# A change to a kernel

A Trainium2 kernel in raw Bass. Each change is traced through the code before it is run; then its result is given, and at the end why.

## The inputs

From the reference program:

~~~python
kernel_name = 'mk_lm_tower_d2_tok_ids768_r4_b6f0ea'
~~~

The reference program's inputs, by name, type and shape:

~~~text
x: int32 [32, 128]
L0_tok_wte: float32 [50257, 192]
L0_tok_W_proj: float32 [512, 192]
L0_tok_ln_w: float32 [192]
L0_tok_ln_b: float32 [192]
L0_tok_W_val: float32 [512, 192]
L0_tok_W_out: float32 [192, 512]
L0_tok_trace0: float32 [8, 64, 64]
L0_attn_W_qkv: float32 [192, 576]
L0_attn_b_qkv: float32 [576]
L0_ffn_Ws: float32 [192, 8]
L0_ffn_bs: float32 [8]
L0_ffn_W1: float32 [8, 192, 768]
L0_ffn_b1: float32 [8, 768]
L0_ffn_W2: float32 [8, 768, 192]
L0_ffn_b2: float32 [8, 192]
L1_attn_Wqk: float32 [16, 192, 192]
L1_attn_Wvk: float32 [16, 12, 192]
L1_ffn_w1: float32 [192, 768]
L1_ffn_b1: float32 [768]
L1_ffn_w2: float32 [768, 192]
L1_ffn_b2: float32 [192]
L1_ffn_router_w: float32 [192, 3]
L1_ffn_router_b: float32 [3]
L1_ffn_w_down: float32 [3, 192, 8]
L1_ffn_w_up: float32 [3, 8, 192]
~~~

## The kernel

This version passes the check below. Parts that the changes do not touch are left out, as marked.

~~~python
from contextlib import ExitStack
import numpy as np
import concourse.bass as bass
from concourse import mybir
P = 128
SEQS, S, D = 32, 128, 192
TOK = SEQS * S
DA, DB = 128, D - 128
DB1 = DB + 1
HEADS0, PH = 8, 64
EXPERTS, F0 = 8, 768
FC = F0 // P
TILES = TOK // P + EXPERTS - 1
HEADS, HO = 16, D // 16
PAIRS = HEADS // 2
LOW, RANK = 3, 8
RD = LOW * RANK + LOW
GS = 4
GROUPS = SEQS // GS
GT = GS * S
# ... lines 21 to 27 stand in the diff
ACT = mybir.ActivationFunctionType
X = mybir.AxisListType.X
def wait(eng, sem, count):
    if isinstance(count, int) and count <= 0:
        return
    assert isinstance(count, int) or count.min_val > 0
    eng.wait_ge(sem, count)
def qa_col(q):
    return slice(q, q + 1) if isinstance(q, int) else bass.ds(q, 1)
def live(step, lag, n, first=0):
# ... lines 38 to 47 left out
class Region:
    def __init__(self, tensor, size):
        self.tensor, self.size, self.at = tensor, size, 0
    def again(self, at=0):
        r = Region(self.tensor, self.size)
        r.at = at
        return r
    def take(self, *shape):
        n = int(np.prod(shape))
        assert self.at + n <= self.size, (self.at, n, self.size)
        v = self.tensor[:, self.at:self.at + n]
        self.at += n
        if len(shape) == 1:
            return v
        names = "abcd"[:len(shape)]
        return v.rearrange(f"p ({' '.join(names)}) -> p {' '.join(names)}", **dict(zip(names, shape)))
    def view(self, *shape):
        return self.again().take(*shape)
class Shared:
    pass
# ... lines 68 to 80 stand in the diff
        k.rd = keep.take(SEQS, RD)
        k.up = keep.take(D)
        k.b1 = keep.take(FC)
        k.ident = keep.take(P)
        k.pmax = keep.take(SEQS)
        k.slot = keep.take(SEQS).bitcast(U32)
        k.tile_expert = keep.take(TILES).bitcast(I32)
# ... lines 88 to 97 stand in the diff
        k.paced = k.sem("paced")
        k.started = k.sem("started")
# ... lines 100 to 110 stand in the diff
    tok, tok2 = k.rows.view(SEQS, D), k.H
    w = k.work.again()
    nrm = w.take(4, D + 1)
    st, mv, ve, rs = w.take(4, 6), w.take(4, 2), w.take(4, 1), w.take(4, 1)
    t_ = k.turned.again()
    nta, ntb = t_.take(SEQS, S + 1), t_.take(SEQS, S + 1)
    zeros = k.wide.again().take(D)
    sem = k.sem
# ... lines 119 to 124 left out
    with nc.Block() as block:
        @block.sync
        def _(sp):
            sp.dma_start(k.ids, A["ids"]).then_inc(ids_in, 16)
            sp.dma_start(k.ident, A["ident"]).then_inc(ident_in, 16)
            sp.wait_ge(zeros_set, 1)
            sp.dma_start(k.sorted_x.rearrange("(t p) d -> p t d", p=P),
                         zeros.unsqueeze(1).to_broadcast([P, TILES, D])).then_inc(k.zero_filled, 16)
            for g in range(GROUPS):
                sp.wait_ge(landed, GS * (g + 1))
                sp.dma_start(tok2[0:S - 2, GS * g:GS * (g + 1), :], tok[2:S, GS * g:GS * (g + 1), :]
                             ).then_inc(shift_dma[g % 2], 16)
                sp.wait_ge(shift_dma[g % 2], 16 * (g // 2 + 1))
                sp.sem_inc(shifted, GS)
            sp.wait_ge(k.zero_filled, 16)
        @block.gpsimd
        def _(pool):
# ... lines 142 to 149 left out
            for s in range(SEQS + 1):
                if s + 3 < SEQS:
                    gather(s + 3)
                if s < SEQS:
                    pool.wait_ge(tok_dma[s % 4], 16 * (s // 4 + 1))
                    pool.sem_inc(landed, 1)
                if s >= 1:
# ... lines 157 to 159 left out
                    pool.tensor_tensor(ve[:, r, :], mv[:, r, 1:2], k.eps, ALU.add).then_inc(eps_in, 1)
# ... lines 161 to 189 left out
        def _(pe):
            pe.wait_ge(ident_in, 16)
            pe.wait_ge(preset, 6)
            for t, j, _ in steps(pe, SEQS, 1, 4):
                if live(t, 1, SEQS):
                    r, b = (j - 1) % 4, k.bank[(j - 1) % 2]
                    first, last = isinstance(t, int) and t == 1, isinstance(t, int) and t == SEQS
# ... lines 197 to 206 left out
        def _(act):
            act.wait_ge(preset, 6)
            for t, j, _ in steps(act, SEQS, 0, 4):
                act.wait_ge(turned_in, t + 1)
                act.copy(nta[:, t, 1:S + 1], k.bank[j % 2][:, 0:S]).then_inc(turned_out, 1)
                act.copy(ntb[0:DB1, t, 1:S + 1], k.bank[j % 2][0:DB1, S:2 * S]).then_inc(turned_out, 1)
def fold_trace(nc, k, A):
# ... lines 214 to 224 left out
    bank, sem = k.bank, k.sem
# ... lines 226 to 228 left out
    with nc.Block() as block:
        @block.sync
        def _(sp):
            for dst, src in (
                (wq[:, 0, :], A["wq_t"][0:DA, :]), (wq[0:DB, 1, :], A["wq_t"][DA:D, :]),
                (wk[:, 0, :], A["wk_t"][0:DA, :]), (wk[0:DB, 1, :], A["wk_t"][DA:D, :]),
                (la, A["ln"][0:DA, :]), (lb[0:DB1, :], A["ln"][DA:D + 1, :]),
                (lta, A["ln_t"][0:DA, :]), (ltb[0:DB, :], A["ln_t"][DA:D, :]),
                (wvt[:, 0, :], A["w_val_t"][0:DA, :]), (wvt[0:DB, 1, :], A["w_val_t"][DA:D, :]),
                (wpt[:, 0, :], A["w_proj_t"][0:DA, :]), (wpt[0:DB, 1, :], A["w_proj_t"][DA:D, :]),
                (wp[0:PH, :, :], A["w_proj_h"]), (wo[0:PH, :, :], A["w_out_h"]),
                (t0[0:PH, :], A["trace0_h"]),
            ):
                sp.dma_start(dst, src).then_inc(weights_in, 16)
        ALL = 16 * 15
        @block.tensor
        def _(pe):
            def two(out, lhs, rhs, chunk_b, signal=None):
                pe.matmul(out, lhs[0], rhs[0], start=True, stop=False)
                mm = pe.matmul(out, lhs[1], rhs[1], start=False, stop=True)
# ... lines 249 to 269 left out
            for h in range(HEADS0):
                b = (3, 4, 5, 6)[h // 2]
                mm = pe.matmul(bank[b][0:PH, D * (h % 2):D * (h % 2 + 1)], trace[0:PH, PH * h:PH * (h + 1)],
# ... lines 273 to 276 left out
            for c, (lo, hi) in enumerate(((0, DA), (DA, D))):
                for h in range(HEADS0):
                    mm = pe.matmul(bank[c][0:hi - lo, 0:D], xt[0:PH, h, lo:hi], wo[0:PH, h, :],
# ... lines 280 to 286 left out
        def _(act):
            act.wait_ge(weights_in, ALL)
            act.mul(t0s[0:PH, :], t0[0:PH, :], DECAY).then_inc(decayed, 1)
            for c, n in enumerate((DA, DB1)):
                act.wait_ge(gram_done, c + 1)
                act.mul(k.gram[0:n, c, :], bank[c][0:n, 0:D + 1], float(D) ** -0.5).then_inc(gram_out, 1)
        @block.vector
        def _(dve):
# ... lines 295 to 304 left out
            dve.scalar_tensor_tensor(trace[0:PH, :], bank[2][0:PH, :], UPD, t0s[0:PH, :],
                                     ALU.mult, ALU.add).then_inc(copied, 1)
# ... lines 307 to 317 left out
def attend_linear(nc, k, A):
    t_ = k.turned.again()
    nta, ntb = t_.take(SEQS, S + 1), t_.take(SEQS, S + 1)
    H, e2, bank, sem = k.H, k.rows.view(SEQS, D), k.bank, k.sem
# ... lines 322 to 325 left out
    ea, et = w.take(2, D), w.take(4, 2, S)
# ... lines 327 to 330 left out
    st, mv, ve, rs = (w.take(2, 4, n) for n in (6, 2, 1, 1))
    small_in, ones_set = sem("b_small_in"), sem("b_ones")
# ... lines 333 to 335 left out
    s_in, s_out, o_in, added = sem("s_in"), sem("s_out"), sem("o_in"), sem("b_added")
    t2_in, t2_out, l_in, l_out, stored = sem("t2_in"), sem("t2_out"), sem("l_in"), sem("l_out"), sem("e2_stored")
    with nc.Block() as block:
        @block.sync
        def _(sp):
# ... lines 341 to 344 left out
            ):
                sp.dma_start(dst, src).then_inc(small_in, 16)
            wd = k.wide.again()
            k.w1a, k.w1b = wd.take(EXPERTS, F0), wd.take(EXPERTS, F0)
            k.w2e = wd.take(EXPERTS, FC, D)
            for q in range(0, EXPERTS, 2):
                sp.dma_start(k.w1a[:, q:q + 2, :], A["w1_e"][0:DA, q:q + 2, :]).then_inc(k.experts_in, 16)
# ... lines 352 to 365 stand in the diff
            for t, j, _ in steps(pool, SEQS, 9, 4):
                if live(t, 0, SEQS):
                    wait(pool, mixed, t - 3)
                    pool.tensor_copy(na[:, j, :], nta[:, t, 0:S]).then_inc(moved, 1)
                    pool.tensor_copy(nb[0:DB1, j, :], ntb[0:DB1, t, 0:S]).then_inc(moved, 1)
                for i, lag in ((0, 3), (1, 9)):
                    if live(t, lag, SEQS):
# ... lines 373 to 381 left out
        def _(pe):
            pe.wait_ge(small_in, 16 * 6)
            for t, j, _ in steps(pe, SEQS, 9, 4):
# ... lines 385 to 390 left out
                if live(t, 3, SEQS):
# ... lines 392 to 395 left out
                    pe.transpose(bank[1][0:DB, S:2 * S], ea[:, r, DA:D], k.ident).then_inc(t1_in, 1)
# ... lines 397 to 515 left out
def route(nc, k):
    lg, oh_w = k.logits, k.turned.again()
    before = k.consts[:, 0:P]
# ... lines 519 to 522 left out
    low, ex, eq, hot, one = (w.take(SEQS, EXPERTS) for _ in range(5))
# ... lines 524 to 529 left out
    e2, bank, sem = k.rows.view(SEQS, D), k.bank, k.sem
# ... lines 531 to 534 left out
    with nc.Block() as block:
        @block.vector
        def _(dve):
# ... lines 538 to 571 left out
            dve.tensor_copy(k.slot, slot_f).then_inc(slots_ready, 1)
# ... lines 573 to 577 left out
        def _(act):
            act.wait_ge(did, 4)
            act.activation(ex, low, ACT.Exp).then_inc(exp_done, 1)
        @block.tensor
        def _(pe):
            pe.wait_ge(did, 8)
            flat = one.rearrange("p s e -> p (s e)")
            pe.matmul(bank[0][:, 0:SEQS * EXPERTS], before, flat, start=True, stop=True).then_inc(ranked, 1)
            pe.matmul(bank[1][:, 0:SEQS * EXPERTS], square, flat, start=True, stop=True).then_inc(ranked, 1)
        @block.gpsimd
        def _(pool):
            pool.wait_ge(k.zero_filled, 16)
            pool.wait_ge(slots_ready, 1)
            for s in range(SEQS):
                pool.indirect_dma_start(k.sorted_x, bass.IndirectOffsetOnAxis(k.slot[:, s:s + 1], 0),
                                        e2[:, s, :], None).then_inc(scattered, 16)
            pool.wait_ge(scattered, 16 * SEQS)
def experts(nc, k, A):
    t_ = k.turned.again()
# ... lines 597 to 607 stand in the diff
    bound = dict(min_val=0, max_val=EXPERTS - 1)
    with nc.Block() as block:
        @block.sync
        def _(sp):
            sp.dma_start(b2, A["b2_e"].partition_broadcast(P)).then_inc(b2_in, 16)
            for t, j, b in steps(sp, TILES, 1, 3):
                if live(t, 0, TILES):
# ... lines 615 to 623 stand in the diff
                if live(t, 1, TILES):
                    s, r = t - 1, (j - 1) % 3
                    e = pe.value_load(k.tile_expert[0:1, bass.ds(s, 1)], **bound)
                    pe.wait_ge(t_out, 2 * s + 2)
                    wait(pe, gelued, 2 * s)
                    for q in range(2):
                        o, c = bank[q][:, 0:HALF], slice(HALF * q, HALF * (q + 1))
# ... lines 631 to 633 left out
                if live(t, 2, TILES):
                    s, r = t - 2, (j - 2) % 3
                    for q in range(2):
                        pe.wait_ge(gelued, 2 * s + 1 + q)
                        wait(pe, v_out, 2 * s - 1 + q)
                        for c in range(3):
                            mm = pe.transpose(bank[2 + q][:, P * c:P * (c + 1)],
                                              hg[:, r, HALF * q + P * c:HALF * q + P * (c + 1)], k.ident)
                        mm.then_inc(v_in, 1)
                if live(t, 3, TILES):
# ... lines 644 to 647 left out
                    for c in range(FC):
                        mm = pe.matmul(bank[4][:, 0:D], ht[:, r, c, :], k.w2e[:, e, c, :],
                                       start=(c == 0), stop=(c == FC - 1))
                    mm.then_inc(w_in, 1)
                if live(t, 0, TILES):
# ... lines 653 to 655 left out
                    pe.transpose(bank[5][0:DB, P:2 * P], xr[:, j, DA:D], k.ident).then_inc(t_in, 1)
        @block.scalar
        def _(act):
            act.wait_ge(ones_set, 3)
            for t, j, b in steps(act, TILES, 3, 3):
# ... lines 661 to 667 left out
                if live(t, 0, TILES):
                    act.wait_ge(t_in, t + 1)
                    wait(act, u_in, 2 * t - 4)
                    act.copy(xt[:, j, 0, :], bank[5][:, 0:P]).then_inc(t_out, 1)
                    act.copy(xt[0:DB, j, 1, :], bank[5][0:DB, P:2 * P]).then_inc(t_out, 1)
                if live(t, 3, TILES):
                    s = t - 3
                    act.wait_ge(y_ready, s + 1)
                    act.dma_start(k.sorted_y[bass.ds(s * P, P), :], yr[:, j, :]).then_inc(y_dma[j], 16)
            for j in range(3):
                act.wait_ge(y_dma[j], 16 * (TILES // 3))
        @block.vector
        def _(dve):
            for r in range(3):
                dve.memset(xt[DB:DB1, r, 1, :], 1.0).then_inc(ones_set, 1)
            dve.wait_ge(b2_in, 16)
            for t, j, b in steps(dve, TILES, 3, 3):
# ... lines 685 to 692 left out
                if live(t, 3, TILES):
                    s = t - 3
                    e = dve.value_load(k.tile_expert[0:1, bass.ds(s, 1)], **bound)
                    dve.wait_ge(w_in, s + 1)
                    wait(dve, y_dma[j], 16 * (b - 1))
# ... lines 698 to 891 stand in the diff
            dve.memset(vz[:, 1, :], 0.0).then_inc(vz_set, 1)
            for r in range(2):
# ... lines 894 to 991 stand in the diff
    g3 = w.take(SEQS, LOW * RANK)
    low, ex, pr, keep, kp, comb = (w.take(SEQS, LOW) for _ in range(6))
    mx, sm, inv, c1, c2, den, dinv = (w.take(SEQS) for _ in range(7))
    AR = LOW * RANK + 1
# ... lines 996 to 1003 left out
    with nc.Block() as block:
# ... lines 1005 to 1053 left out
        def _(act):
            act.wait_ge(did, 2)
            act.activation(ex, low, ACT.Exp).then_inc(exped, 1)
            act.activation(g3, k.rd[:, :, 0:LOW * RANK], ACT.Gelu).then_inc(gelued3, 1)
            for g in groups(act):
                for f in range(FC):
                    act.wait_ge(u_in, FC * g + f + 1)
                    wait(act, o_in, GS * g)
                    act.activation(ht[:, f, :], bank[f % 3][:, :], ACT.Gelu, bias=k.b1[:, f:f + 1]
                                   ).then_inc(gelued, 1)
        @block.tensor
        def _(pe):
            for g in groups(pe):
                e4 = k.e4_all[:, bass.ds(g * GS, GS), :, :]
                for f in range(FC):
# ... lines 1069 to 1073 left out
                    if f == 4:
                        pe.wait_ge(al_in, g + 1)
                        wait(pe, al_out, g)
                        for j in range(GS):
                            mm = pe.transpose(bank[3][0:AR, S * j:S * (j + 1)], al4[:, j, :], k.ident)
                        mm.then_inc(al_t, 1)
                pe.wait_ge(al_out, g + 1)
                for j in range(GS):
# ... lines 1082 to 1085 left out
                    for f in range(FC):
                        pe.wait_ge(gelued, FC * g + f + 1)
                        mm = pe.matmul(o, ht[:, f, c], k.w2[:, f, :], start=False, stop=(f == FC - 1))
                    mm.then_inc(o_in, 1)
        @block.sync
        def _(sp):
            for g in groups(sp):
                for j in range(GS):
                    sp.wait_ge(summed, GS * g + j + 1)
                    sp.dma_start(out[bass.ds((GS * g + j) * S, S), :], ob[:, j, :]).then_inc(stored[j], 16)
            for j in range(GS):
                sp.wait_ge(stored[j], 16 * GROUPS)
def kernel(**inputs):
# ... lines 1099 to 1104 left out
    rd = np.zeros((D + 1, RD), np.float32)
# ... lines 1106 to 1108 left out
    wz = np.zeros((D, PAIRS, 3 * P), np.float32)
# ... lines 1110 to 1114 left out
    lag = place[None, :] - place[:, None]
# ... lines 1116 to 1119 left out
    arrays = {
# ... lines 1121 to 1128 left out
        "ln_t": np.concatenate([np.diag(ln_w), ln_b[:, None]], axis=1),
        "w_val_t": x["L0_tok_W_val"].T, "w_proj_t": x["L0_tok_W_proj"].T,
        "w_proj_h": x["L0_tok_W_proj"].reshape(HEADS0, PH, D).transpose(1, 0, 2),
        "w_out_h": x["L0_tok_W_out"].T.reshape(HEADS0, PH, D).transpose(1, 0, 2),
        "trace0_h": x["L0_tok_trace0"].transpose(1, 0, 2).reshape(PH, HEADS0 * PH),
        "ws_aug": np.concatenate([x["L0_ffn_Ws"], x["L0_ffn_bs"][None]]),
# ... lines 1135 to 1141 stand in the diff
        "up_aug": np.concatenate([x["L1_ffn_w_up"].reshape(LOW * RANK, D), x["L1_ffn_b2"][None]]),
    }
    nc = bacc.Bacc("TRN2", target_bir_lowering=False, num_devices=1)
    sent, args = {}, {}
    for name, a in arrays.items():
        a = np.ascontiguousarray(a)
# ... lines 1148 to 1153 left out
~~~

## The check

Each version is built for the chip and then run in the instruction-level simulator with its race detector on. The run must end, and the outputs must be finite and agree with the reference within bounds. A version can fail by a data race, a semaphore race, a deadlock, NaN or inf, wrong values, a read of memory that it has not written, or a refusal by the build. The simulator fills memory that was never written with NaN and refuses most reads of bytes that still belong to an earlier tile.

## Change 1, to the kernel above

~~~diff
--- before.py
+++ after.py
@@ -21,7 +21,11 @@
 EPS = 1e-5
 DECAY, LR = 0.99, 0.1
 ALPHA = 0.99
+HG, HP = 2, PAIRS // 2
+HT = HG * S
+WZ = PAIRS * 3 * P + D
 F32 = mybir.dt.float32
+F32R = mybir.dt.float32r
 I32 = mybir.dt.int32
 U32 = mybir.dt.uint32
 ALU = mybir.AluOpType
@@ -68,13 +72,13 @@
 def tower(nc, A, out):
     with ExitStack() as ctx:
         k = Shared()
+        k.ctx = ctx
         k.sem = lambda name: ctx.enter_context(nc.semaphore(name))
         def region(name, size):
             return Region(ctx.enter_context(nc.sbuf_tensor(name, [P, size], F32)), size)
         k.bank = [ctx.enter_context(nc.psum_tensor(f"bank{i}", [P, 512], F32)) for i in range(8)]
-        keep = region("keep", 10700)
+        keep = region("keep", 10316)
         k.H = keep.take(SEQS, D)
-        k.wvk = keep.take(2, D)
         k.w1 = keep.take(2, F0)
         k.w2 = keep.take(FC, D)
         k.rdw = keep.take(2, RD)
@@ -88,10 +92,7 @@
         k.ids = keep.take(SEQS).bitcast(I32)
         k.half_neg = keep.take(1)
         k.eps = keep.take(1)
-        k.wide = region("wide", 2 * EXPERTS * F0 + EXPERTS * FC * D)
-        k.rows = region("rows", SEQS * D)
         k.turned = region("turned", 2 * SEQS * (S + 1))
-        k.work = region("work", 6350)
         k.sorted_x = nc.dram_tensor("sorted_x", (TILES * P, D), F32, kind="Internal").ap()
         k.sorted_y = nc.dram_tensor("sorted_y", (TILES * P, D), F32, kind="Internal").ap()
         k.zero_filled = k.sem("zero_filled")
@@ -100,11 +101,23 @@
         k.late_in = k.sem("late_in")
         k.experts_in = k.sem("experts_in")
         k.wz_in = k.sem("wz_in")
-        embed(nc, k, A)
-        fold_trace(nc, k, A)
-        attend_linear(nc, k, A)
-        route(nc, k)
-        experts(nc, k, A)
+        with ExitStack() as left:
+            k.wide = Region(left.enter_context(nc.sbuf_tensor(
+                "wide", [P, 2 * EXPERTS * F0 + EXPERTS * FC * D], F32)), 2 * EXPERTS * F0 + EXPERTS * FC * D)
+            with ExitStack() as right:
+                k.rows = Region(right.enter_context(nc.sbuf_tensor("rows", [P, SEQS * D], F32, side="right")),
+                                SEQS * D)
+                k.work = Region(right.enter_context(nc.sbuf_tensor("work", [P, 6350], F32, side="right")), 6350)
+                embed(nc, k, A)
+                fold_trace(nc, k, A)
+                attend_linear(nc, k, A)
+                route(nc, k)
+            k.wz = ctx.enter_context(nc.sbuf_tensor("wz_high_and_b", [P, 2, WZ], F32R, side="right"))
+            k.raw_a = ctx.enter_context(nc.sbuf_tensor("wz_a", [P, WZ], F32, side="right"))
+            with nc.sbuf_tensor("wz_b", [P, WZ], F32, side="right") as k.raw_b:
+                pass
+            k.wz_low = ctx.enter_context(nc.sbuf_tensor("wz_low", [P, WZ], F32R, side="right"))
+            experts(nc, k, A)
         attend(nc, k, A)
         feed_forward(nc, k, out)
 def embed(nc, k, A):
@@ -352,14 +365,13 @@
                 sp.dma_start(k.w1b[0:DB1, q:q + 2, :], A["w1_e"][DA:D + 1, q:q + 2, :]).then_inc(k.experts_in, 16)
                 sp.dma_start(k.w2e[:, q:q + 2, :, :], A["w2_e"][:, q:q + 2, :, :]).then_inc(k.experts_in, 16)
             for dst, src in (
-                (k.wvk[:, 0, :], A["wvk_t"][0:DA, :]), (k.wvk[0:DB, 1, :], A["wvk_t"][DA:D, :]),
                 (k.w1[:, 0, :], A["w1_l"][0:DA, :]), (k.w1[0:DB, 1, :], A["w1_l"][DA:D, :]),
                 (k.w2, A["w2_l"]), (k.b1, A["b1_l"]), (k.up[0:LOW * RANK + 1, :], A["up_aug"]),
                 (k.rdw[:, 0, :], A["rd_aug"][0:DA, :]), (k.rdw[0:DB1, 1, :], A["rd_aug"][DA:D + 1, :]),
             ):
                 sp.dma_start(dst, src).then_inc(k.late_in, 16)
             sp.wait_ge(k.experts_in, 16 * 12)
-            sp.wait_ge(k.late_in, 16 * 9)
+            sp.wait_ge(k.late_in, 16 * 7)
         @block.gpsimd
         def _(pool):
             pool.wait_ge(ones_set, 6)
@@ -597,11 +609,10 @@
     xr, xt = t_.take(3, D), t_.take(3, 2, P)
     hg, ht, yr = t_.take(3, F0), t_.take(3, FC, P), t_.take(3, D)
     b2 = t_.take(EXPERTS, D)
-    k.wz = k.rows.view(2, PAIRS, 3 * P)
     bank, sem = k.bank, k.sem
     x_dma = [sem(f"x_dma{i}") for i in range(3)]
     y_dma = [sem(f"y_dma{i}") for i in range(3)]
-    b2_in, ones_set = sem("b2_in"), sem("c_ones")
+    b2_in, ones_set, split = sem("b2_in"), sem("c_ones"), sem("c_split")
     t_in, t_out, u_in, gelued = sem("c_t_in"), sem("c_t_out"), sem("c_u_in"), sem("c_gelued")
     v_in, v_out, w_in, y_ready = sem("c_v_in"), sem("c_v_out"), sem("c_w_in"), sem("c_y_ready")
     HALF = F0 // 2
@@ -615,9 +626,19 @@
                     wait(sp, t_in, t - 2)
                     sp.dma_start(xr[:, j, :], k.sorted_x[bass.ds(t * P, P), :]).then_inc(x_dma[j], 16)
                 if isinstance(t, int) and t == 2:
-                    sp.dma_start(k.wz[:, 0, :, :], A["wz"][0:DA]).then_inc(k.wz_in, 16)
-                    sp.dma_start(k.wz[0:DB, 1, :, :], A["wz"][DA:D]).then_inc(k.wz_in, 16)
-            sp.wait_ge(k.wz_in, 32)
+                    sp.dma_start(k.raw_a[:, :], A["wz"][0:DA]).then_inc(k.wz_in, 16)
+                    sp.dma_start(k.raw_b[0:DB, :], A["wz"][DA:D]).then_inc(k.wz_in, 16)
+                    sp.dma_start(k.raw_b[DB:P, :], A["wz"][DA:D]).then_inc(k.wz_in, 16)
+        @block.gpsimd
+        def _(pool):
+            pool.wait_ge(k.wz_in, 48)
+            pool.tensor_copy(k.wz[:, 0, :], k.raw_a[:, :]).then_inc(split, 1)
+            pool.tensor_copy(k.wz[:, 1, :], k.raw_b[:, :]).then_inc(split, 1)
+            pool.wait_ge(split, 2)
+            pool.tensor_tensor(k.wz[DB:P, 1, :], k.raw_b[DB:P, :], k.wz[DB:P, 1, :], ALU.subtract
+                               ).then_inc(split, 1)
+            pool.wait_ge(split, 3)
+            pool.tensor_tensor(k.wz_low[:, :], k.raw_a[:, :], k.wz[:, 0, :], ALU.subtract).then_inc(split, 1)
         @block.tensor
         def _(pe):
             for t, j, b in steps(pe, TILES, 3, 3):
@@ -698,194 +719,213 @@
                     dve.tensor_tensor(yr[:, j, :], bank[4][:, 0:D], b2[:, e, :], ALU.add).then_inc(y_ready, 1)
 def attend(nc, k, A):
     H, bank, sem = k.H, k.bank, k.sem
-    wz = k.wz
-    w = k.wide.again()
-    z = [(w.take(2 * GS, GT), w.take(GS, GT)) for _ in range(2)]
-    cur, ahead = w.take(2, GT), w.take(2, GT)
-    probs = w.take(2, 2 * GS, S)
+    wz, wz_low = k.wz, k.wz_low
+    VALUES = slice(PAIRS * 3 * P, WZ)
+    et = k.ctx.enter_context(nc.sbuf_tensor("tokens_turned", [P, 2, 4, HT], F32R))
+    AH, BH, AL, BL = range(4)
+    z = [k.ctx.enter_context(nc.sbuf_tensor(f"z{h}", [P, 3, 2, HP, HT], F32R)) for h in range(2)]
+    k.free = Region(k.ctx.enter_context(nc.sbuf_tensor("d_free", [P, 7200], F32)), 7200)
+    w = k.free
+    raw = Region(k.raw_a, WZ)
+    probs = raw.take(2, 2 * HP, S)
+    vk = raw.take(4, D)
     vz = w.take(2, 876)
-    vk, e3 = w.take(GS, D), w.take(2, 2 * P)
+    e3, e3s = w.take(2, 2 * P), w.take(2, 2, 2 * P)
     e4, e4t = w.take(2, D), w.take(2, 2, S)
-    neg, sums, rec = w.take(2, 2 * GS), w.take(2, 2 * GS), w.take(2, 2 * GS)
+    neg, sums, rec = w.take(2, 2 * HP), w.take(2, 2 * HP), w.take(2, 2 * HP)
     st, mv, ve, rs = (w.take(2, 4, n) for n in (6, 2, 1, 1))
     k.e4_all = k.turned.again().take(SEQS, 2, S)
     y = k.turned.again(2112).take(SEQS, D)
-    y_dma = [sem(f"yg_dma{i}") for i in range(GROUPS)]
+    YG = 4
+    y_dma = [sem(f"yg_dma{i}") for i in range(SEQS // YG)]
     vz_set, ones_set = sem("vz_set"), sem("d_ones")
     hy, ln3 = sem("d_hy"), [sem("d3_" + n) for n in ("stats", "aggr", "eps", "rstd", "normed")]
     ln4 = [sem("d4_" + n) for n in ("stats", "aggr", "eps", "rstd", "normed")]
-    t3_in, t3_out, cur_in, vk_in, vk_out = (sem("d_" + n) for n in ("t3_in", "t3_out", "cur_in", "vk_in", "vk_out"))
+    split, t3_in, t3_out, vk_in, vk_out = (sem("d_" + n) for n in ("split", "t3_in", "t3_out", "vk_in", "vk_out"))
     z_in = [sem(f"z_in{c}") for c in range(3)]
+    high_out = [sem(f"z_high_out{c}") for c in range(3)]
     z_out = [sem(f"z_out{c}") for c in range(3)]
     s_in = [sem(f"d_s_in{c}") for c in range(2)]
     maxed = [sem(f"d_maxed{c}") for c in range(2)]
     exped = [sem(f"d_exped{c}") for c in range(2)]
     recip, vz_out, pv_in, added = sem("d_recip"), sem("d_vz_out"), sem("d_pv_in"), sem("d_added")
     t4_in, t4_out, e4_kept, r_in, r_out = (sem("d_" + n) for n in ("t4_in", "t4_out", "e4_kept", "r_in", "r_out"))
-    C = 2 * GS
-    LEAD = 10
+    C = 8
+    LEAD = 6
     N = SEQS * 2
     def substeps(eng):
         for n in range(-LEAD, C):
             yield n // C, n % C
-        with eng.Fori(1, GROUPS - 2, 1) as g:
+        with eng.Fori(1, N // C - 1, 1) as g:
             for c in range(C):
                 yield g, c
-        for n in range(C * (GROUPS - 2), N + 5):
+        for n in range(N - C, N + 5):
             yield n // C, n % C
     def on(n, lo=0, hi=N):
         return not isinstance(n, int) or lo <= n < hi
+    def seq_at(g, at):
+        if at % 4 >= HG:
+            return None, None
+        i = HG * (at // 4) + at % 4
+        q = 4 * g + i
+        return (q, i % 4) if on(q, 0, SEQS) else (None, None)
     def seq_ahead(g, c, lag):
-        c -= lag
-        if c >= C - 2:
-            return GS * (g + 2) + c - (C - 2), (c - (C - 2)) % 4
-        if -2 <= c < 0:
-            return GS * (g + 1) + c + 2, c + 2
-        if 0 <= c < 2:
-            return GS * (g + 1) + c + 2, c + 2
-        return None, None
+        return seq_at(g, c - lag + 6)
     def seq_behind(g, c, lag):
-        c -= lag
-        if c >= GS:
-            return GS * g + c - GS, c - GS
-        if -GS <= c < 0:
-            return GS * (g - 1) + c + GS, c + GS
-        return None, None
-    def seqs_on(q):
-        return q is not None and on(q, 0, SEQS)
+        return seq_at(g, c - lag - 2)
     with nc.Block() as block:
         @block.gpsimd
         def _(pool):
             def gather(q):
                 pool.indirect_dma_start(y[:, q, :], None, k.sorted_y,
                                         bass.IndirectOffsetOnAxis(k.slot[:, q:q + 1], 0)
-                                        ).then_inc(y_dma[q // GS], 16)
+                                        ).then_inc(y_dma[q // YG], 16)
             pool.sem_inc(e4_kept, 2)
-            for q in range(GS):
+            for q in range(YG):
                 gather(q)
-            asked = GS
+            asked = YG
             for g, c in substeps(pool):
                 n = C * g + c
                 for q, r, (stats, aggr, eps_in, rstd, normed), i in (
                         (*seq_ahead(g, c, 0), ln3, 0), (*seq_behind(g, c, 1), ln4, 1)):
-                    if seqs_on(q):
+                    if q is not None:
                         pool.wait_ge(aggr, q + 1)
                         pool.tensor_tensor(ve[:, i, r, :], mv[:, i, r, 1:2], k.eps, ALU.add
                                            ).then_inc(eps_in, 1)
                         pool.wait_ge(eps_in, q + 1)
                         pool.tensor_tensor(rs[:, i, r, :], ve[:, i, r, :], k.half_neg, ALU.pow
                                            ).then_inc(rstd, 1)
+                q, r = seq_ahead(g, c, 1)
+                if q is not None:
+                    pool.wait_ge(ln3[4], q + 1)
+                    wait(pool, t3_in, q - 1)
+                    pool.tensor_copy(e3s[:, r % 2, 0, :].bitcast(F32R), e3[:, r % 2, :]).then_inc(split, 1)
+                    pool.wait_ge(split, 2 * q + 1)
+                    pool.tensor_tensor(e3s[:, r % 2, 1, :], e3[:, r % 2, :], e3s[:, r % 2, 0, :], ALU.subtract
+                                       ).then_inc(split, 1)
                 while isinstance(n, int) and asked < SEQS and asked < 2 * (n + LEAD) + 6:
                     gather(asked)
                     asked += 1
                 q, r = seq_behind(g, c, 3)
-                if seqs_on(q):
+                if q is not None:
                     pool.wait_ge(t4_out, 2 * q + 2)
-                    if isinstance(n, int):
-                        wait(pool, ln3[0], min(SEQS, q + 9))
                     pool.tensor_copy(k.e4_all[:, q, 0, :], e4t[:, r % 2, 0, :]).then_inc(e4_kept, 1)
                     pool.tensor_copy(k.e4_all[0:DB, q, 1, :], e4t[0:DB, r % 2, 1, :]).then_inc(e4_kept, 1)
         @block.tensor
         def _(pe):
             pe.wait_ge(vz_set, 2)
             for g, c in substeps(pe):
-                n, half, j = C * g + c, c // GS, c % GS
-                par = c % 2
+                n, half, j = C * g + c, (c // HG) % 2, c % HG
+                par, slot = c % 2, c // 4
                 cols = slice(S * j, S * (j + 1))
                 if on(n):
                     for i in range(3):
-                        pe.wait_ge(z_out[i], n - j + GS)
-                    pe.wait_ge(cur_in, GS * g + j + 1)
-                    za, zc = z[half]
+                        pe.wait_ge(z_out[i], n - j + HG)
+                    e, zz = et[:, slot], z[half]
                     for odd in range(2):
-                        o = bank[odd][:, :].rearrange("p (a b) -> p a b", a=GS)
+                        o = bank[odd][:, :].rearrange("p (a b) -> p a b", a=HP)
                         rows = slice(DB * odd, DB * (odd + 1))
+                        high, low, b = (zz[:, i, odd, :, cols] for i in range(3))
                         wait(pe, exped[odd], n)
-                        pe.matmul(o, cur[:, 0, cols], za[:, odd::2, cols], start=True, stop=False)
-                        pe.matmul(o, cur[rows, 1, cols], zc[rows, :, cols], start=False, stop=True
+                        pe.matmul(o, e[:, AH, cols], high, start=True, stop=False)
+                        pe.matmul(o, e[:, AL, cols], high, start=False, stop=False)
+                        pe.matmul(o, e[:, AH, cols], low, start=False, stop=False)
+                        pe.matmul(o, e[:, BH, cols], b, start=False, stop=False)
+                        pe.matmul(o, e[rows, BL, cols], zz[rows, 2, odd, :, cols], start=False, stop=True
                                   ).then_inc(s_in[odd], 1)
+                if on(n, -HG, N - HG):
+                    src = et[:, (slot + half) % 2]
+                    wait(pe, t3_out, 4 * g + HG * (slot + half + 1))
+                    for i in (2, 0, 1):
+                        wait(pe, z_out[i], n + HG)
+                        for pp in range(2):
+                            m = 3 * P * (HP * (1 - half) + 2 * j + pp) + P * i
+                            m = slice(m, m + P)
+                            o = bank[2 + i][:, HT * pp:HT * (pp + 1)]
+                            pe.matmul(o, wz[:, 0, m], src[:, AH, :], start=True, stop=False)
+                            pe.matmul(o, wz[:, 0, m], src[:, AL, :], start=False, stop=False)
+                            pe.matmul(o, wz_low[:, m], src[:, AH, :], start=False, stop=False)
+                            pe.matmul(o, wz[:, 1, m], src[:, BH, :], start=False, stop=False)
+                            mm = pe.matmul(o, wz[0:DB, 1, m], src[0:DB, BL, :], start=False, stop=True)
+                        mm.then_inc(z_in[i], 1)
                 if on(n - 1):
                     pe.wait_ge(vz_out, 2 * n)
                     for odd in range(2):
                         pe.wait_ge(exped[odd], n)
                     wait(pe, added, n - 1)
-                    for i in range(2 * GS):
+                    for i in range(2 * HP):
                         mm = pe.matmul(bank[5][:, 0:96], probs[:, 1 - par, i, :], vz[:, 1 - par, 96 * i:96 * i + 96],
-                                       start=(i == 0), stop=(i == 2 * GS - 1))
+                                       start=(i == 0), stop=(i == 2 * HP - 1))
                     mm.then_inc(pv_in, 1)
                 q, r = seq_behind(g, c, 4)
-                if seqs_on(q):
+                if q is not None:
                     pe.wait_ge(t4_out, 2 * q + 2)
                     pe.matmul(bank[7][:, 256:256 + RD], e4t[:, r % 2, 0, :], k.rdw[:, 0, :],
                               start=True, stop=False)
                     pe.matmul(bank[7][:, 256:256 + RD], e4t[0:DB1, r % 2, 1, :], k.rdw[0:DB1, 1, :],
                               start=False, stop=True).then_inc(r_in, 1)
-                q1 = GS * (g + 1) + j
-                if half == 0 and on(q1, 0, SEQS):
-                    pe.wait_ge(ln3[4], q1 + 1)
-                    wait(pe, t3_out, q1)
-                    wait(pe, vk_out, GS * g + GS)
-                    pe.transpose(bank[6][:, 0:S], e3[:, j % 2, 0:P], k.ident)
-                    pe.transpose(bank[6][:, S:2 * S], e3[:, j % 2, P:2 * P], k.ident).then_inc(t3_in, 1)
+                q, r = seq_ahead(g, c, 2)
+                if q is not None:
+                    pe.wait_ge(split, 2 * q + 2)
+                    wait(pe, t3_out, q)
+                    for i in range(4):
+                        mm = pe.transpose(bank[6][:, S * i:S * (i + 1)],
+                                          e3s[:, r % 2, i // 2, P * (i % 2):P * (i % 2) + P], k.ident)
+                    mm.then_inc(t3_in, 1)
                 q, r = seq_behind(g, c, 3)
-                if seqs_on(q):
+                if q is not None:
                     pe.wait_ge(ln4[4], q + 1)
                     wait(pe, r_out, q)
                     pe.transpose(bank[7][:, 0:S], e4[:, r % 2, 0:DA], k.ident)
                     pe.transpose(bank[7][0:DB, S:2 * S], e4[:, r % 2, DA:D], k.ident).then_inc(t4_in, 1)
-                if on(n, -GS, N - GS):
-                    src = ahead if half else cur
-                    if half:
-                        pe.wait_ge(t3_out, GS * (g + 2))
-                    else:
-                        pe.wait_ge(cur_in, GS * (g + 1))
-                    if isinstance(n, int) and n == -GS:
-                        pe.wait_ge(k.wz_in, 32)
-                    pair = GS * (1 - half) + j
-                    for i in range(3):
-                        wait(pe, z_out[i], n + GS)
-                        m = slice(P * i, P * (i + 1))
-                        pe.matmul(bank[2 + i][:, :], wz[:, 0, pair, m], src[:, 0, :], start=True, stop=False)
-                        pe.matmul(bank[2 + i][:, :], wz[0:DB, 1, pair, m], src[0:DB, 1, :],
-                                  start=False, stop=True).then_inc(z_in[i], 1)
-                if half == 1 and on(q1, 0, SEQS):
-                    pe.wait_ge(cur_in, q1 + 1)
-                    wait(pe, vk_out, q1)
-                    pe.matmul(bank[6][:, 256:256 + D], cur[:, 0, cols], k.wvk[:, 0, :], start=True, stop=False)
-                    pe.matmul(bank[6][:, 256:256 + D], cur[0:DB, 1, cols], k.wvk[0:DB, 1, :],
-                              start=False, stop=True).then_inc(vk_in, 1)
+                q, r = seq_ahead(g, c, 4)
+                if q is not None:
+                    e, cc = et[:, r // HG], slice(S * (r % HG), S * (r % HG + 1))
+                    o = bank[5][:, 96:96 + D]
+                    wait(pe, vk_out, q)
+                    pe.matmul(o, e[:, AH, cc], wz[:, 0, VALUES], start=True, stop=False)
+                    pe.matmul(o, e[:, AL, cc], wz[:, 0, VALUES], start=False, stop=False)
+                    pe.matmul(o, e[:, AH, cc], wz_low[:, VALUES], start=False, stop=False)
+                    pe.matmul(o, e[:, BH, cc], wz[:, 1, VALUES], start=False, stop=False)
+                    pe.matmul(o, e[0:DB, BL, cc], wz[0:DB, 1, VALUES], start=False, stop=True).then_inc(vk_in, 1)
         @block.scalar
         def _(act):
             act.wait_ge(ones_set, 2)
             for g, c in substeps(act):
-                n, half, j = C * g + c, c // GS, c % GS
+                n, half, j = C * g + c, (c // HG) % 2, c % HG
                 par = c % 2
                 if on(n):
                     for odd in range(2):
                         act.wait_ge(maxed[odd], n + 1)
                         wait(act, pv_in, n - 1)
-                        for i in range(GS):
-                            a = GS * odd + i
+                        for i in range(HP):
+                            a = HP * odd + i
                             ins = act.activation(probs[:, par, a, :], bank[odd][:, S * i:S * (i + 1)], ACT.Exp,
                                                  bias=neg[:, par, a:a + 1], accum_out=sums[:, par, a:a + 1])
                         ins.then_inc(exped[odd], 1)
-                q1 = GS * (g + 1) + j
-                if half == 0 and on(q1, 0, SEQS):
-                    act.wait_ge(t3_in, q1 + 1)
-                    wait(act, z_in[2], C * g + GS)
-                    wait(act, cur_in, GS * (g + 1))
-                    act.copy(ahead[:, :, S * j:S * (j + 1)],
-                             bank[6][:, 0:2 * S].rearrange("p (a b) -> p a b", a=2)).then_inc(t3_out, 1)
+                if on(n, -HG, N - HG):
+                    zz, two = z[1 - half], slice(2 * j, 2 * j + 2)
+                    for i in (2, 0, 1):
+                        act.wait_ge(z_in[i], n + HG + 1)
+                        wait(act, s_in[1], n - j)
+                        b = bank[2 + i][:, :].rearrange("p (a b) -> p a b", a=2)
+                        if i < 2:
+                            act.copy(zz[:, 0, i, two, :], b).then_inc(high_out[i], 1)
+                        else:
+                            act.copy(zz[0:DB, 2, 0, two, :], b[0:DB]).then_inc(high_out[i], 1)
+                            act.copy(zz[DB:P, 2, 1, two, :], b[DB:P]).then_inc(high_out[i], 1)
+                q, r = seq_ahead(g, c, 2)
+                if q is not None:
+                    act.wait_ge(t3_in, q + 1)
+                    wait(act, s_in[1], n - j)
+                    act.copy(et[:, r // HG, :, S * j:S * (j + 1)],
+                             bank[6][:, :].rearrange("p (a b) -> p a b", a=4)).then_inc(t3_out, 1)
                 q, r = seq_behind(g, c, 3)
-                if seqs_on(q):
+                if q is not None:
                     act.wait_ge(t4_in, q + 1)
                     wait(act, e4_kept, 2 * q)
                     act.copy(e4t[:, r % 2, 0, :], bank[7][:, 0:S]).then_inc(t4_out, 1)
                     act.copy(e4t[0:DB, r % 2, 1, :], bank[7][0:DB, S:2 * S]).then_inc(t4_out, 1)
-                if on(n, -GS, N - GS):
-                    act.wait_ge(z_in[1], n + GS + 1)
-                    wait(act, s_in[1], n - j)
-                    act.copy(z[1 - half][0][:, 2 * j + 1, :], bank[3][:, :]).then_inc(z_out[1], 1)
         @block.vector
         def _(dve):
             dve.memset(vz[:, 0, :], 0.0).then_inc(vz_set, 1)
@@ -894,98 +934,99 @@
                 dve.memset(e4t[DB:DB1, r, 1, :], 1.0).then_inc(ones_set, 1)
             dve.wait_ge(vz_set, 2)
             for g, c in substeps(dve):
-                n, half, j = C * g + c, c // GS, c % GS
+                n, half, j = C * g + c, (c // HG) % 2, c % HG
                 par = c % 2
-                q1 = GS * (g + 1) + j
                 if on(n):
                     for odd in range(2):
                         dve.wait_ge(s_in[odd], n + 1)
-                        dve.tensor_reduce(neg[:, par, GS * odd:GS * (odd + 1)],
-                                          bank[odd][:, :].rearrange("p (a b) -> p a b", a=GS),
+                        dve.tensor_reduce(neg[:, par, HP * odd:HP * (odd + 1)],
+                                          bank[odd][:, :].rearrange("p (a b) -> p a b", a=HP),
                                           X, ALU.max, negate=True).then_inc(maxed[odd], 1)
                 q, r = seq_ahead(g, c, 1)
-                if seqs_on(q):
+                if q is not None:
                     dve.wait_ge(ln3[3], q + 1)
-                    wait(dve, t3_in, q - 1)
+                    wait(dve, split, 2 * q - 2)
                     dve.tensor_scalar(e3[:, r % 2, 0:D], H[:, q, :], mv[:, 0, r, 0:1], rs[:, 0, r, :],
                                       ALU.subtract, ALU.mult)
                     dve.tensor_scalar(e3[:, r % 2, D:2 * P], H[:, q, DA:D], mv[:, 0, r, 0:1], rs[:, 0, r, :],
                                       ALU.subtract, ALU.mult).then_inc(ln3[4], 1)
                 q, r = seq_behind(g, c, 2)
-                if seqs_on(q):
+                if q is not None:
                     dve.wait_ge(ln4[3], q + 1)
                     wait(dve, t4_in, q - 1)
                     dve.tensor_scalar(e4[:, r % 2, :], H[:, q, :], mv[:, 1, r, 0:1], rs[:, 1, r, :],
                                       ALU.subtract, ALU.mult).then_inc(ln4[4], 1)
-                if on(n - 1):
-                    dve.wait_ge(pv_in, n)
-                    last = GS * g + (c - 1) % GS if c else GS * g - 1
-                    hcols = slice(96 * (((c - 1) % C) // GS), 96 * (((c - 1) % C) // GS) + 96)
-                    dve.tensor_tensor(H[:, last, hcols], H[:, last, hcols], bank[5][:, 0:96], ALU.add
-                                      ).then_inc(added, 1)
-                q, r = seq_behind(g, c, 4)
-                if seqs_on(q):
-                    dve.wait_ge(r_in, q + 1)
-                    dve.tensor_copy(k.rd[:, q, :], bank[7][:, 256:256 + RD]).then_inc(r_out, 1)
                 qa, ra = seq_ahead(g, c, 0)
-                if seqs_on(qa):
+                if qa is not None:
                     if isinstance(qa, int):
-                        dve.wait_ge(y_dma[qa // GS], 16 * GS)
+                        dve.wait_ge(y_dma[qa // YG], 16 * YG)
                     dve.scalar_tensor_tensor(H[:, qa, :], y[:, qa, :], k.pmax[:, qa_col(qa)], H[:, qa, :],
                                              ALU.mult, ALU.add).then_inc(hy, 1)
-                if half == 1 and on(q1, 0, SEQS):
-                    dve.wait_ge(t3_out, q1 + 1)
-                    if on(n):
-                        dve.wait_ge(s_in[1], n + 1)
-                    wait(dve, z_in[2], C * g + C)
-                    dve.tensor_copy(cur[:, :, S * j:S * (j + 1)], ahead[:, :, S * j:S * (j + 1)]
-                                    ).then_inc(cur_in, 1)
-                if on(n, -GS, N - GS):
-                    dve.wait_ge(z_in[0], n + GS + 1)
-                    wait(dve, s_in[1], n - j)
-                    dve.tensor_copy(z[1 - half][0][:, 2 * j, :], bank[2][:, :]).then_inc(z_out[0], 1)
-                if seqs_on(qa):
-                    dve.wait_ge(hy, qa + 1)
-                    dve.sem_inc(k.paced)
-                    dve.bn_stats(st[:, 0, ra, :], H[:, qa, :]).then_inc(ln3[0], 1)
-                qb, rb = seq_behind(g, c, 1)
-                if seqs_on(qb):
-                    dve.wait_ge(added, n)
-                    dve.sem_inc(k.paced)
-                    dve.bn_stats(st[:, 1, rb, :], H[:, qb, :]).then_inc(ln4[0], 1)
                 if on(n):
                     for odd in range(2):
                         dve.wait_ge(exped[odd], n + 1)
                     dve.reciprocal(rec[:, par, :], sums[:, par, :]).then_inc(recip, 1)
+                if on(n, -HG, N - HG):
+                    zz, two = z[1 - half], slice(2 * j, 2 * j + 2)
+                    for i in (2, 0, 1):
+                        b = bank[2 + i][:, :].rearrange("p (a b) -> p a b", a=2)
+                        if i < 2:
+                            dve.wait_ge(high_out[i], n + HG + 1)
+                            dve.tensor_tensor(zz[:, 1, i, two, :], b, zz[:, 0, i, two, :], ALU.subtract
+                                              ).then_inc(z_out[i], 1)
+                        else:
+                            dve.wait_ge(high_out[i], 2 * (n + HG + 1))
+                            dve.tensor_tensor(zz[DB:P, 2, 0, two, :], b[0:DB], zz[0:DB, 2, 0, two, :],
+                                              ALU.subtract)
+                            dve.tensor_tensor(zz[0:DB, 2, 1, two, :], b[DB:P], zz[DB:P, 2, 1, two, :],
+                                              ALU.subtract).then_inc(z_out[i], 1)
+                if qa is not None:
+                    dve.wait_ge(hy, qa + 1)
+                    dve.sem_inc(k.paced)
+                    dve.bn_stats(st[:, 0, ra, :], H[:, qa, :]).then_inc(ln3[0], 1)
+                if on(n):
+                    q = 4 * g + HG * (c // 4) + j
+                    dve.wait_ge(recip, n + 1)
+                    wait(dve, vk_out, q + 1)
+                    wait(dve, pv_in, n - 1)
+                    for odd in range(2):
+                        at = (HP * odd) * 96 + HO * odd
+                        o = vz[:, par, at:at + 480].rearrange("p (a b) -> p a b", a=HP)[:, :, 0:HO]
+                        v = vk[:, HG * (c // 4) + j, 96 * half:96 * half + 96].rearrange("p (a b) -> p a b", a=HP)
+                        dve.tensor_tensor(o, v[:, :, HO * odd:HO * (odd + 1)],
+                                          rec[:, par, HP * odd:HP * (odd + 1)].unsqueeze(2).to_broadcast(
+                                              [P, HP, HO]), ALU.mult).then_inc(vz_out, 1)
+                q, r = seq_ahead(g, c, 4)
+                if q is not None:
+                    dve.wait_ge(vk_in, q + 1)
+                    dve.tensor_copy(vk[:, r, :], bank[5][:, 96:96 + D]).then_inc(vk_out, 1)
+                if on(n - 1):
+                    dve.wait_ge(pv_in, n)
+                    before = c - 1
+                    last = 4 * g + HG * (before // 4) + before % HG
+                    hcols = 96 * ((before // HG) % 2)
+                    dve.tensor_tensor(H[:, last, hcols:hcols + 96], H[:, last, hcols:hcols + 96],
+                                      bank[5][:, 0:96], ALU.add).then_inc(added, 1)
+                q, r = seq_behind(g, c, 4)
+                if q is not None:
+                    dve.wait_ge(r_in, q + 1)
+                    dve.tensor_copy(k.rd[:, q, :], bank[7][:, 256:256 + RD]).then_inc(r_out, 1)
+                qb, rb = seq_behind(g, c, 1)
+                if qb is not None:
+                    dve.wait_ge(added, n)
+                    dve.sem_inc(k.paced)
+                    dve.bn_stats(st[:, 1, rb, :], H[:, qb, :]).then_inc(ln4[0], 1)
                 for q, r, i, lns in ((qa, ra, 0, ln3), (qb, rb, 1, ln4)):
-                    if seqs_on(q):
+                    if q is not None:
                         dve.wait_ge(lns[0], q + 1)
                         dve.sem_inc(k.paced)
                         dve.bn_aggr(mv[:, i, r, :], st[:, i, r, :]).then_inc(lns[1], 1)
-                if on(n):
-                    dve.wait_ge(recip, n + 1)
-                    wait(dve, vk_out, GS * g + j + 1)
-                    wait(dve, pv_in, n - 1)
-                    for odd in range(2):
-                        at = (GS * odd) * 96 + HO * odd
-                        o = vz[:, par, at:at + 480].rearrange("p (a b) -> p a b", a=GS)[:, :, 0:HO]
-                        v = vk[:, j, 96 * half:96 * half + 96].rearrange("p (a b) -> p a b", a=GS)
-                        dve.tensor_tensor(o, v[:, :, HO * odd:HO * (odd + 1)],
-                                          rec[:, par, GS * odd:GS * (odd + 1)].unsqueeze(2).to_broadcast(
-                                              [P, GS, HO]), ALU.mult).then_inc(vz_out, 1)
-                if on(n, -GS, N - GS):
-                    dve.wait_ge(z_in[2], n + GS + 1)
-                    dve.tensor_copy(z[1 - half][1][:, j, :], bank[4][:, :]).then_inc(z_out[2], 1)
-                if half == 1 and on(q1, 0, SEQS):
-                    dve.wait_ge(vk_in, q1 + 1)
-                    wait(dve, vz_out, 2 * n + 2)
-                    dve.tensor_copy(vk[:, j, :], bank[6][:, 256:256 + D]).then_inc(vk_out, 1)
                 if isinstance(n, int) and n == C - 1:
-                    for i in range(GROUPS):
-                        dve.wait_ge(y_dma[i], 16 * GS)
+                    for i in range(SEQS // YG):
+                        dve.wait_ge(y_dma[i], 16 * YG)
 def feed_forward(nc, k, out):
     H, bank, sem = k.H, k.bank, k.sem
-    w = k.wide.again()
+    w = k.free.again()
     ht, ob = w.take(FC, GT), w.take(GS, D)
     al = w.take(SEQS, LOW * RANK + 1)
     al4, at = w.take(GS, LOW * RANK + 1), w.take(GT)
@@ -1135,7 +1176,7 @@
         "w1_e": np.concatenate([x["L0_ffn_W1"].transpose(1, 0, 2), x["L0_ffn_b1"][None]]),
         "w2_e": x["L0_ffn_W2"].reshape(EXPERTS, FC, P, D).transpose(2, 0, 1, 3),
         "b2_e": x["L0_ffn_b2"],
-        "wz": wz, "wvk_t": x["L1_attn_Wvk"].reshape(D, D).T,
+        "wz": np.concatenate([wz.reshape(D, PAIRS * 3 * P), x["L1_attn_Wvk"].reshape(D, D).T], axis=1),
         "w1_l": x["L1_ffn_w1"], "b1_l": x["L1_ffn_b1"].reshape(FC, P).T,
         "w2_l": x["L1_ffn_w2"].reshape(FC, P, D).transpose(1, 0, 2),
         "rd_aug": rd,
~~~

### Trace

1. Hunks in diff order.
 - Constants: HG=2, HP=4, HT=256, WZ=8*3*128+192=3264, F32R.
 - `tower`: `keep` shrinks to 10316 and loses `wvk`. `wide`, `rows` and `work` become scoped. `wz`, `raw_a`, `raw_b` and `wz_low` are allocated on the right side.
 - `attend_linear`: two DMAs dropped, `late_in` waits for 7.
 - `experts`: raw loads go to `raw_a`/`raw_b`, `wz_in` reaches 48, and a gpsimd block splits into high and low with `c_split`.
 - `attend`: rewritten with pairs of sequences, `et`, `z`, `e3s`, banks 0-7, and new semaphores `split` and `high_out`. `cur`/`ahead` are gone. Value products move from bank 6 to bank 5, and the order of the DVE and PE pieces changes.
 - `feed_forward` takes `k.free`. The host concatenates Wvk into `wz`.

2. Space. `keep` takes 6144+1536+1152+54+864+192+6+128+32+32+39+32+2=10213 words, under 10316. In bytes: keep 41264, turned 33024, wide 86016, rows 24576, work 25400; total 210280. During `experts`: 41264+33024+86016+26112+13056+13056=212528. During `attend`, wide (86016) gives way to et 8192 + z 49152 + free 28800 = 86144, so 212656. The Trainium skill's SBUF page gives about 208 KiB usable, 212992 bytes. The printed regions fit, with about 170 bytes to spare.

3. Does `wz_low` clobber `raw_b`, whose bytes it takes? The last reader of `raw_b` is the third pool instruction, and `pool.wait_ge(split, 3)` stands before the write of `wz_low`. The DMAs are complete by `wait_ge(k.wz_in, 48)`, three times 16. Closed.

4. Loop indices. `seq_at` gives q only where `at % 4 < 2`. With `seq_ahead(g,c,0)`, at=c+6: n=-6 (g=-1,c=2) gives at=8, q=0; n=-5 gives q=1; n=-2 and -1 give 2 and 3; n=2 and 3 give 4 and 5. The Fori runs g=1..6, so q reaches 4*6+7=31. The epilogue starts at n=56; ahead values are then 32 or more and are dropped until lagged ones remain. Indices are in range.

5. `z` buffers. At n=-2 (half=1, j=0, slot=1), `src = et[:, (1+1)%2]` is slot 0, and `t3_out` must be -4+2*3=2, which q=0 and q=1 supply at n=-4 and -3. At n=0 the scores wait `z_out >= 2`, given by steps -2 and -1. ACT overwrites `z[1-half]` after `wait(act, s_in[1], n - j)`; the previous reader was step n-j-1, whose increment makes the count n-j. The DVE low parts follow `high_out`. No fault there.

6. `et` reuse. q=4 is copied at n=4 into slot 0 after `s_in[1] >= 4`, so step 3's scores are done, and the `z` and value products of that slot came earlier on PE. Pool's `e3s` waits `t3_in >= q-1`, and DVE's `e3` waits `split >= 2q-2`. Both match the two-deep buffers.

7. Bank 5 now holds PV (columns 0:96) and values (96:288). Does DVE read one part while PE writes the other? On steps with values, DVE copies `vk` after `vk_in` and then reads PV; the next PV waits `added`. Reads and writes stay apart, but this forces DVE to wait for PE's last piece of the step before anything below it.

8. That wait needs testing against PE's order. PE in one step runs: scores, z, PV, `r` (behind, lag 4), t3, t4 (behind, lag 3), values (ahead, lag 4). DVE in one step runs: ..., `dve.wait_ge(vk_in, q + 1)` and its copy, then `added`, then `dve.wait_ge(r_in, q + 1)` and the copy that increments `r_out`. t4 has `wait(pe, r_out, q)`. Do the three pieces meet in one step?

9. Residues. Lag 3 behind: at=c-5, active for c in {1,2,5,6}. Lag 4 behind: at=c-6, active for {2,3,6,7}. Lag 4 ahead: at=c+2, active for {2,3,6,7}. They meet at c=2 and c=6.

10. First meeting, n=6 (g=0, c=6). Behind lag 4: at=0, q=0, so PE issues the first `r`. Behind lag 3: at=1, q=1, so t4 does `wait(pe, r_out, 1)`. That integer is positive, so a wait is emitted. Ahead lag 4: at=8, q=4, so the values come after t4 on PE.
 - `r_out` starts at 0. Its only printed increment is the DVE copy of `k.rd`, and its first is for q=0 at n=6.
 - DVE at n=6 first reaches `dve.wait_ge(vk_in, 5)`. The value products were q=0 at n=-2, q=1 at n=-1, q=2 at n=2, q=3 at n=3, so `vk_in` stands at 4; the fifth is PE's q=4 at n=6, behind t4.
 - PE therefore waits for `r_out >= 1`, which DVE gives only after `vk_in >= 5`, which PE gives only after t4. This is a cycle.

11. Does an escape exist? At n=5 t4 is for q=0 and its count 0 returns without a wait, so the loop does arrive at n=6. No initial `sem_inc` on `r_out` is printed; `pool.sem_inc(e4_kept, 2)` seeds another semaphore. Both queues execute in program order, and a wait blocks the instructions after it. The old code put the DVE `r` copy ahead of its late `vk` copy, so there the `r` copy did not stand behind the value wait.

12. Reach before n=6. `ln4[4] >= 2` for q=1 comes from DVE at n=5 (at=c-4=1). Y gathers: q=4 at n=2 needs `y_dma[1]`=64, and pool has asked for 20 by the end of n=1. PV at n=6 needs `vz_out` 12, produced through DVE step 5. Nothing else printed blocks earlier.

13. Remaining places. `feed_forward`'s printed takes sum to 6820, under 7200. `y` against `e4_all`: q overwrites at most row q of `y`, already consumed. F32R matmul operands are all written as F32R (`et`, `z`, `wz`, `wz_low`); the Trainium skill does not say what a builder would require there.

14. Weighing: the only fault found is the PE/DVE cycle at n=6 in `attend`, certain on every schedule because both orders are program orders. The tight space and the F32R operands remain smaller risks of a build refusal. The forecast is that the run stops in a deadlock.

Verdict before the run: it deadlocks (chance of passing: 4 in 100).

### Result

The version deadlocked.

~~~text
DeadlockException: Deadlock detected!
simulate(): machine quiescent with 24 timeline(s) still parked — deadlock:
  core 0 I-4765: parked on SemWait { wait: SyncWait { sync_type: semaphore, id: 194, ant_name: Some("d3_aggr"), wait_mode: sem_ge_imm, wait_value: Some(7), wait_reg: None }, receive_overhead_ns: 35 }
  core 0 I-5558: parked on SemWait { wait: SyncWait { sync_type: semaphore, id: 231, ant_name: Some("d_r_out"), wait_mode: sem_ge_imm, wait_value: Some(1), wait_reg: None }, receive_overhead_ns: 29 }
  core 0 I-6972: parked on SemWait { wait: SyncWait { sync_type: semaphore, id: 227, ant_name: Some("d_t4_in"), wait_mode: sem_ge_imm, wait_value: Some(2), wait_reg: None }, receive_overhead_ns: 4 }
[cut]
~~~

## Trying a fix

Step 10 found it. The second printed line parks on `d_r_out` at 1, the wait of t4 for q=1 at n=6. `d3_aggr` at 7 is Pool's for q=6 in that step, and `d_t4_in` at 2 is ACT's; both only follow. The message is cut after three waits. DVE's `r` copy must precede its `vk` wait; `added` must stay behind it for bank 5.

~~~diff
--- before.py
+++ after.py
@@ -997,4 +997,8 @@
                                           rec[:, par, HP * odd:HP * (odd + 1)].unsqueeze(2).to_broadcast(
                                               [P, HP, HO]), ALU.mult).then_inc(vz_out, 1)
+                q, r = seq_behind(g, c, 4)
+                if q is not None:
+                    dve.wait_ge(r_in, q + 1)
+                    dve.tensor_copy(k.rd[:, q, :], bank[7][:, 256:256 + RD]).then_inc(r_out, 1)
                 q, r = seq_ahead(g, c, 4)
                 if q is not None:
@@ -1008,8 +1012,4 @@
                     dve.tensor_tensor(H[:, last, hcols:hcols + 96], H[:, last, hcols:hcols + 96],
                                       bank[5][:, 0:96], ALU.add).then_inc(added, 1)
-                q, r = seq_behind(g, c, 4)
-                if q is not None:
-                    dve.wait_ge(r_in, q + 1)
-                    dve.tensor_copy(k.rd[:, q, :], bank[7][:, 256:256 + RD]).then_inc(r_out, 1)
                 qb, rb = seq_behind(g, c, 1)
                 if qb is not None:
~~~

PE issues `r` before t4 and the value products, so DVE can raise `r_out` without needing `vk_in`. Then t4, the values, the `vk` copy and `added` follow in turn. Bank 5 keeps its protection, since DVE still reads PV only after `vk_in`. No count and no space total changes. The remaining risk is a fault after n=6 that the deadlock hid, in the steady loop, the epilogue or the F32R precision; the recounted buffers and lags show none. Chance of passing: 86 in 100.

The patched version passed the check.

The run bears out that the second printed wait is one side of the cycle; the other side, DVE's wait on `vk_in`, is read from the code, since the message is cut. Nothing hidden by the deadlock fails the check; it was not run on a chip. The patch cures the cycle. It adds no effective order, since PE issues `r` before the values, and gives up no part of the change. "DVE's `r` copy must precede" is too strong: moving PE's value products ahead of t4, after `r`, would break the cycle too.

## Why change 1 failed

The deciding rule is in the code: each engine's stream runs in order, and a wait holds back everything behind it, so two streams with opposite orders of supply and need cannot proceed. Before the change DVE's `vk` copy stood near the end of its step, so it did not stand ahead of the `rd` copy. The Trainium skill's overview says engines synchronise only through semaphores, so a chip would hang too (not run).

The trace in hindsight. Step 10 decided it, with step 9 finding the residues where the pieces meet and step 8 the two orders. Step 7 names the bank 5 protection that the patched version keeps. Step 12 is borne out, since the run reached n=6. The runs settle two doubts of step 14: the space and the F32R operands did not stop the build, and the patched version passed. Step 11 rested on no printed seed of `r_out`, which the parked wait for 1 confirms. The trace named no second fault, and none showed.

To carry over. When pieces of a software pipeline are reordered on two engines, list for each residue of the step which pieces run together, and check that the waits close no cycle, in which each engine waits ahead of the instruction that the other's wait needs. Start at the first step where all of them are active. One such order alone is harmless: in the patched version PE's wait on `r_out` still stands ahead of the value products that DVE waits for.
